# Ternary weight quantisation of the second feed-forward layer rebuilt on scaled fp8 rounding, with a new unit schedule and residual stores on one queue

A Trainium2 kernel in raw Bass for eight cores, reviewed for correctness before it was run.

## The reference

~~~python
import numpy as np
import jax
import jax.numpy as jnp
def _softmax(x, axis=-1):
    return jax.nn.softmax(x, axis=axis)
def _gelu(x):
    return jax.nn.gelu(x, approximate=True)
def _silu(x):
    return jax.nn.silu(x)
def _sigmoid(x):
    return jax.nn.sigmoid(x)
def _layernorm(x, axis=-1, eps=1e-5):
    m = jnp.mean(x, axis=axis, keepdims=True)
    v = jnp.var(x, axis=axis, keepdims=True)
    return (x - m) / jnp.sqrt(v + eps)
def _scatter_add(tgt, idx, src, axis=0):
    return tgt.at[idx].add(src)
def _segment_sum(src, seg, n):
    return jax.ops.segment_sum(src, seg, n)
kernel_name = 'mk_prb_d2_jaxref_1024_47300c'
def setup_inputs(seed: int = 0):
    np.random.seed(seed)
    _w = jnp.asarray
    def _L0_attn_setup():
        import math
        import jax, jax.numpy as jnp
        import numpy as np
        DIM = 1024
        B, T = (4, 2048)
        key = jax.random.key(seed)
        ks = jax.random.split(key, 7)
        std = 0.02
        x = jax.random.normal(ks[0], (B, T, DIM), dtype=jnp.float32)
        Wq = jax.random.normal(ks[1], (DIM, DIM), dtype=jnp.float32) * std
        Wk = jax.random.normal(ks[2], (DIM, DIM), dtype=jnp.float32) * std
        Wv = jax.random.normal(ks[3], (DIM, DIM), dtype=jnp.float32) * std
        Wo = jax.random.normal(ks[4], (DIM, DIM), dtype=jnp.float32) * std
        Wd = jax.random.normal(ks[5], (1, DIM), dtype=jnp.float32) * std
        bd = jnp.full((1,), 3.0, dtype=jnp.float32)
        out_scale = jnp.full((1,), 0.1, dtype=jnp.float32)
        return {'x': x, 'Wq': Wq, 'Wk': Wk, 'Wv': Wv, 'Wo': Wo, 'Wd': Wd, 'bd': bd, 'out_scale': out_scale}
    _L0_attn_in = _L0_attn_setup()
    def _L0_ffn_setup():
        import jax, jax.numpy as jnp
        import numpy as np
        INT4_QMAX = 7.0
        def simulate_quantize_int4(w):
            scale = jnp.max(jnp.abs(w)) / INT4_QMAX
            q = jnp.clip(jnp.round(w / scale), -8.0, 7.0)
            return q * scale
        key = jax.random.key(seed)
        k_x, k_w, k_bias, k_a, k_b = jax.random.split(key, 5)
        d_in, features, rank = (1024, 1024, 16)
        x = jax.random.normal(k_x, (4, 8192, d_in), dtype=jnp.float32)
        kernel = jax.random.normal(k_w, (d_in, features), dtype=jnp.float32)
        bias = jax.random.normal(k_bias, (features,), dtype=jnp.float32)
        a = jax.random.normal(k_a, (d_in, rank), dtype=jnp.float32) * (1.0 / np.sqrt(d_in))
        b = jax.random.normal(k_b, (rank, features), dtype=jnp.float32) * 0.01
        return {'x': x, 'kernel': kernel, 'bias': bias, 'a': a, 'b': b}
    _L0_ffn_in = _L0_ffn_setup()
    def _L1_attn_setup():
        import jax, jax.numpy as jnp
        import numpy as np
        B, T, D, C = (4, 8192, 1024, 64)
        key = jax.random.key(seed)
        k1, k2, k3 = jax.random.split(key, 3)
        out = jax.random.normal(k1, (B, T, D), jnp.float32)
        W_write = jax.random.normal(k2, (D, D), jnp.float32) / np.float32(np.sqrt(D))
        W_read = jax.random.normal(k3, (D, D), jnp.float32) / np.float32(np.sqrt(D))
        decay = jnp.float32(4.6)
        log_alpha = jnp.log(jnp.float32(0.03))
        return {'out': out, 'W_write': W_write, 'W_read': W_read, 'decay': decay, 'log_alpha': log_alpha}
    _L1_attn_in = _L1_attn_setup()
    def _L1_ffn_setup():
        import jax, jax.numpy as jnp
        import numpy as np
        EPS = 1e-05
        def _quantize(W):
            gamma = jnp.mean(jnp.abs(W))
            return jnp.clip(jnp.round(W / (gamma + EPS)), -1.0, 1.0)
        key = jax.random.key(seed)
        k_x, k_w1, k_b1, k_w2, k_b2 = jax.random.split(key, 5)
        n_embd = 1024
        d_ff = 4 * n_embd
        B, S = (4, 4096)
        bound1 = 1.0 / np.sqrt(n_embd)
        bound2 = 1.0 / np.sqrt(d_ff)
        x = jax.random.normal(k_x, (B, S, n_embd), dtype=jnp.float32)
        W1 = jax.random.uniform(k_w1, (d_ff, n_embd), jnp.float32, -bound1, bound1)
        b1 = jax.random.uniform(k_b1, (d_ff,), jnp.float32, -bound1, bound1)
        W2 = jax.random.uniform(k_w2, (n_embd, d_ff), jnp.float32, -bound2, bound2)
        b2 = jax.random.uniform(k_b2, (n_embd,), jnp.float32, -bound2, bound2)
        return {'x': x, 'W1': W1, 'b1': b1, 'W2': W2, 'b2': b2}
    _L1_ffn_in = _L1_ffn_setup()
    _d = {
        "L0_attn_x": _L0_attn_in["x"],
        "L0_attn_Wq": _L0_attn_in["Wq"],
        "L0_attn_Wk": _L0_attn_in["Wk"],
        "L0_attn_Wv": _L0_attn_in["Wv"],
        "L0_attn_Wo": _L0_attn_in["Wo"],
        "L0_attn_Wd": _L0_attn_in["Wd"],
        "L0_attn_bd": _L0_attn_in["bd"],
        "L0_attn_out_scale": _L0_attn_in["out_scale"],
        "L0_ffn_kernel": _L0_ffn_in["kernel"],
        "L0_ffn_bias": _L0_ffn_in["bias"],
        "L0_ffn_a": _L0_ffn_in["a"],
        "L0_ffn_b": _L0_ffn_in["b"],
        "L1_attn_W_write": _L1_attn_in["W_write"],
        "L1_attn_W_read": _L1_attn_in["W_read"],
        "L1_attn_decay": _L1_attn_in["decay"],
        "L1_attn_log_alpha": _L1_attn_in["log_alpha"],
        "L1_ffn_W1": _L1_ffn_in["W1"],
        "L1_ffn_b1": _L1_ffn_in["b1"],
        "L1_ffn_W2": _L1_ffn_in["W2"],
        "L1_ffn_b2": _L1_ffn_in["b2"],
    }
    _x0 = _d["L0_attn_x"]
    _d["L0_attn_x"] = jax.random.normal(jax.random.fold_in(jax.random.key(seed), 1), (8, 2048, 1024), dtype=_x0.dtype)
    del _x0
    return _d
def reference(L0_attn_x, L0_attn_Wq, L0_attn_Wk, L0_attn_Wv, L0_attn_Wo, L0_attn_Wd, L0_attn_bd, L0_attn_out_scale, L0_ffn_kernel, L0_ffn_bias, L0_ffn_a, L0_ffn_b, L1_attn_W_write, L1_attn_W_read, L1_attn_decay, L1_attn_log_alpha, L1_ffn_W1, L1_ffn_b1, L1_ffn_W2, L1_ffn_b2):
    def _L0_attn_ref(x, Wq, Wk, Wv, Wo, Wd, bd, out_scale):
        import math
        import jax, jax.numpy as jnp
        import numpy as np
        DIM = 1024
        B, T = (4, 2048)
        Bsz, Tlen, dim = x.shape
        scale = 1.0 / math.sqrt(dim)
        q = jnp.einsum('btd,ed->bte', x, Wq)
        k = jnp.einsum('btd,ed->bte', x, Wk)
        v = jnp.einsum('btd,ed->bte', x, Wv)
        scores = jnp.einsum('btd,bsd->bts', q, k) * scale
        decay_logits = jnp.einsum('btd,ed->bte', x, Wd)[..., 0] + bd
        decay = jax.nn.sigmoid(decay_logits)
        pos = jnp.arange(Tlen)
        diff = pos[None, :] - pos[:, None]
        causal = (diff > 0).astype(x.dtype)
        log_decay = jnp.log(decay + 1e-08)
        dist = jnp.clip(diff.astype(x.dtype) - 1.0, 0.0)
        log_weights = log_decay[:, None, :] * dist[None, :, :]
        weights = jnp.exp(log_weights) * causal[None, :, :]
        scores = scores * weights
        retrieved = jnp.einsum('bts,bsd->btd', scores, v)
        out = jnp.einsum('btd,ed->bte', retrieved, Wo) * out_scale
        return out
    def _L0_ffn_ref(x, kernel, bias, a, b):
        import jax, jax.numpy as jnp
        import numpy as np
        INT4_QMAX = 7.0
        def simulate_quantize_int4(w):
            scale = jnp.max(jnp.abs(w)) / INT4_QMAX
            q = jnp.clip(jnp.round(w / scale), -8.0, 7.0)
            return q * scale
        w = simulate_quantize_int4(kernel)
        y = jnp.einsum('bsd,df->bsf', x, w) + bias
        lora = jnp.einsum('bsr,rf->bsf', jnp.einsum('bsd,dr->bsr', x, a), b)
        return y + lora
    def _L1_attn_ref(out, W_write, W_read, decay, log_alpha):
        import jax, jax.numpy as jnp
        import numpy as np
        B, T, D, C = (4, 8192, 1024, 64)
        Bd, Td, Dd = out.shape
        nC = Td // C
        out32 = out.astype(jnp.float32)
        gamma = jax.nn.sigmoid(decay)
        log_gamma = jnp.log(gamma)
        v = out32 @ W_write.T
        wk = jnp.pad(out32[:, :-1], ((0, 0), (1, 0), (0, 0)))
        rk = out32
        p = jnp.arange(C)
        diffs = jnp.maximum(p[:, None] - 1 - p[None, :], 0)
        causal = (p[:, None] > p[None, :]).astype(jnp.float32)
        M = jnp.exp(diffs * log_gamma) * causal
        dec_inter = gamma ** p
        gw = gamma ** (C - 1 - p)
        gC = gamma ** C
        def chunk(x):
            return x.reshape(Bd, nC, C, Dd).transpose(1, 0, 2, 3)
        rk_c, wk_c, v_c = (chunk(rk), chunk(wk), chunk(v))
        def body(W, xs):
            r, w, vv = xs
            inter = jnp.einsum('bde,bce->bcd', W, r) * dec_inter[None, :, None]
            S = jnp.einsum('bcd,bed->bce', r, w)
            intra = jnp.einsum('bce,bed->bcd', S * M, vv)
            W_new = gC * W + jnp.einsum('bcd,bce->bde', vv * gw[None, :, None], w)
            return (W_new, inter + intra)
        W0 = jnp.zeros((Bd, Dd, Dd), jnp.float32)
        _, reads = jax.lax.scan(body, W0, (rk_c, wk_c, v_c))
        reads = reads.transpose(1, 0, 2, 3).reshape(Bd, Td, Dd)
        alpha = jnp.exp(log_alpha)
        return out + alpha * (reads @ W_read.T).astype(out.dtype)
    def _L1_ffn_ref(x, W1, b1, W2, b2):
        import jax, jax.numpy as jnp
        import numpy as np
        EPS = 1e-05
        def _quantize(W):
            gamma = jnp.mean(jnp.abs(W))
            return jnp.clip(jnp.round(W / (gamma + EPS)), -1.0, 1.0)
        Wq1 = _quantize(W1)
        Wq2 = _quantize(W2)
        h = jax.nn.relu(jnp.einsum('bsd,fd->bsf', x, Wq1) + b1)
        out = jnp.einsum('bsf,df->bsd', h, Wq2) + b2
        return out
    x = L0_attn_x
    xn = _layernorm(x, axis=-1)
    x = x + _L0_attn_ref(xn, L0_attn_Wq, L0_attn_Wk, L0_attn_Wv, L0_attn_Wo, L0_attn_Wd, L0_attn_bd, L0_attn_out_scale) + _L0_ffn_ref(xn, L0_ffn_kernel, L0_ffn_bias, L0_ffn_a, L0_ffn_b)
    xn = _layernorm(x, axis=-1)
    x = x + _L1_attn_ref(xn, L1_attn_W_write, L1_attn_W_read, L1_attn_decay, L1_attn_log_alpha) + _L1_ffn_ref(xn, L1_ffn_W1, L1_ffn_b1, L1_ffn_W2, L1_ffn_b2)
    return x
~~~

## The kernel before

This version passed the check below.

Parts that the change does not touch are left out, as marked.

~~~python
import numpy as np
import ml_dtypes
import concourse.bass as bass
import concourse.mybir as mybir
from concourse.bass_utils import run_bass_kernel_spmd
F32 = mybir.dt.float32
BF16 = mybir.dt.bfloat16
FP8 = mybir.dt.float8e4
AF = mybir.ActivationFunctionType
ALU = mybir.AluOpType
AX = mybir.AxisListType
D = 1024
T = 2048
NC8 = 8
NT = 4
TS = 512
NCH = 16
DFF = 4096
NF = 32
CH = 2064
PAD = 16
NEG = -1.0e30
MAGIC = 12582912.0
EPS_LN = 1.0e-5
EPS_BN = 1.0e-5
EPS_LD = 1.0e-8
S_RX, S_CT, S_B1, S_IN = 0, 16, 80, 112
S_N = 128
class Queue:
    def __init__(self, nc, ctx, name):
        cm = nc.semaphore("s_" + name)
        self.sem = cm.__enter__()
        ctx.append(cm)
        self.count = 0
        self.prog = []
    def do(self, fn, *after):
        self.count += 1
        self.prog.append((after, fn, self.sem, 1))
        return (self.sem, self.count)
    def quiet(self, fn, *after):
        self.prog.append((after, fn, None, 0))
    def emit(self, eng):
        seen = {}
        for after, fn, sem, inc in self.prog:
            for tok in after:
                if tok is None:
                    continue
# ... lines 48 to 51 left out
            inst = fn(eng)
            if inst is not None and inc:
                inst.then_inc(sem, inc)
class Chan:
    def __init__(self, nc, ctx, name):
        cm = nc.semaphore("d_" + name)
        self.sem = cm.__enter__()
        ctx.append(cm)
        self.count = 0
    def dma(self, q, dst, src, *after, **kw):
        self.count += 16
        q.prog.append((after, lambda e: e.dma_start(dst, src, **kw), self.sem, 16))
        return (self.sem, self.count)
    def turn(self, q, dst, src, *after):
        self.count += 16
        q.prog.append((after, lambda e: e.dma_start_transpose(dst, src), self.sem, 16))
        return (self.sem, self.count)
def build_nc():
    nc = bass.Bass("TRN2", target_bir_lowering=False)
    ctx = []
    def din(name, shape, dt=F32):
        return nc.dram_tensor(name, shape, dt, kind="ExternalInput").ap()
# ... lines 74 to 92 left out
    out = nc.dram_tensor("out", [T, D], F32, kind="ExternalOutput").ap()
    res_d = nc.dram_tensor("res_d", [T, D], F32, kind="Internal").ap()
    bnc = nc.dram_tensor("bnc", [1, 16], F32, kind="Internal").ap()
    def sb(name, shape, dt):
        cm = nc.sbuf_tensor(name, shape, dt)
        h = cm.__enter__()
        ctx.append(cm)
        return h
    def chan(name):
        return Chan(nc, ctx, name)
    XN = sb("XN", [128, NC8 * CH], BF16)
    V = sb("V", [128, NCH * 1024], BF16)
    R = [sb(f"R{k}", [128, 8192], BF16) for k in range(6)]
    P = sb("P", [128, NCH * 512], BF16)
    XR = sb("XR", [128, 4096], F32)
    ident = sb("identS", [128, 128], BF16)
    MC = sb("MC", [128, 1024], F32)
    MS, CV = MC[:, 0:512], MC[:, 512:1024]
# ... lines 111 to 117 left out
    PF = P.ap().bitcast(F32)
    mask = [Rf[0][:, 512 * k:512 * k + 512] for k in range(3)]
    Bc = Rf[0][:, 1536:2048]
    DT = Rf[0][:, 2048:2560]
    b0r = Rf[0][:, 2560:3584]
    NG = R[0][:, 7168:7680]
    A8b = sb("A8b", [128, 1024], FP8)
    A8s = [A8[:, :], A8b[:, :]]
    wdr = PF[:, 0:1024]
    wdj = P[:, 6144:7168]
# ... lines 128 to 133 left out
    st_slot = [slot4[6], slot4[7], Rf[1][:, 2048:3072], Rf[1][:, 3072:4096]]
    pb = []
    for k in range(8):
        cm = nc.psum_tensor(f"pb{k}", [128, 512], F32)
        pb.append(cm.__enter__())
        ctx.append(cm)
    pbB = [b.ap().bitcast(BF16) for b in pb]
    pe = Queue(nc, ctx, "pe")
    dve = Queue(nc, ctx, "dve")
    act = Queue(nc, ctx, "act")
    pool = Queue(nc, ctx, "pool")
    sp = Queue(nc, ctx, "sp")
    ncol = [0]
    def cols(n=1):
        a = ncol[0]
        ncol[0] += n
        assert ncol[0] <= 208
        return col[:, a:a + n]
    c_eps, c_eld, c_mh = cols(), cols(), cols()
    st = [cols(12) for _ in range(2)]
    mv = [cols(2) for _ in range(3)]
    lnv = [cols() for _ in range(3)]
    rs = [cols() for _ in range(3)]
    r1 = [cols() for _ in range(3)]
    nm = [cols() for _ in range(3)]
    logit = cols(16)
    ldt = cols(16)
    ld = cols(16)
    wsum = small[:, S_CT:S_CT + 64]
    wmx = cols(5)
    wmr = cols()
    r0, s0 = cols(), cols()
    gs, gsr = cols(2), cols(2)
    thr, nthr = cols(2), cols(2)
    eg, gam, lg, alp = cols(), cols(), cols(), cols()
    rx = cols(16)
    osc = small[:, S_IN + 1:S_IN + 2]
    ldb_t = cols(16)
    def ps_ring():
        freed = [None] * 8
        nxt = [0]
        def take():
            b = nxt[0]
            nxt[0] = (b + 1) % 8
            return b
        return freed, take
    freed, take = ps_ring()
    def group(b, pairs, osl=None):
        n = len(pairs)
        tok = None
        for k, pr in enumerate(pairs):
            lhs, rhs = pr[0], pr[1]
            toks = list(pr[2:])
            if k == 0:
                toks += [freed[b]]
            o = pb[b][:, :] if osl is None else pb[b][:, 0:osl]
            fn = (lambda t, o=o, lhs=lhs, rhs=rhs, f=(k == 0), l=(k == n - 1):
                  t.matmul(o, lhs, rhs, start=f, stop=l))
            if k == n - 1:
                tok = pe.do(fn, *toks)
            else:
                pe.quiet(fn, *toks)
        return tok
    def xn(dc, t0, n):
        a = dc * CH + PAD + t0
        return XN[:, a:a + n]
    def xkey(dc, i):
        a = dc * CH + PAD - 1 + 128 * i
        return XN[:, a:a + 128]
    ch_c = [chan(f"c{k}") for k in range(9)]
    t_small = ch_c[0].dma(act, small[:, :], small_in)
    t_ident = ch_c[1].dma(act, ident[:, :], ident_in)
    dve.quiet(lambda v: v.memset(c_eps, EPS_LN))
    dve.quiet(lambda v: v.memset(c_eld, EPS_LD))
    t_cst = dve.do(lambda v: v.memset(c_mh, -0.5))
    t_z = None
    for dc in range(NC8):
        t_z = dve.do(lambda v, dc=dc: v.memset(XN[:, dc * CH:dc * CH + PAD], 0.0))
    def rows(w, k, n=1):
        if n == 1:
            return bass.AP(w.tensor, k * 128 * D, [[D, 128], [1, D]])
        return bass.AP(w.tensor, k * 128 * D, [[D, 128], [128 * D, n], [1, D]])
    ch_v = [chan(f"wv{k}") for k in range(8)]
    ch_o = [chan(f"wo{k}") for k in range(8)]
    t_v, t_o = [], []
    for k in range(8):
        t_v.append(ch_v[k].dma(pool, R[0][:, k * 1024:(k + 1) * 1024], rows(Wv, k)))
        t_o.append(ch_o[k].dma(pool, R[1][:, k * 1024:(k + 1) * 1024], rows(WoT, k)))
    xr = [XR[:, 1024 * k:1024 * k + 1024] for k in range(4)]
    xna = [xnat[:, 0:1024], xnat[:, 1024:2048]]
    ch_x = [chan(f"x{k}") for k in range(4)]
    ch_ys = [chan(f"ys{k}") for k in range(6)]
    ch_yt = [chan(f"yt{k}") for k in range(6)]
    xr_free = [None] * 4
    nat_free = [()] * 2
    st_free = [None] * 2
    seq = [0]
    def ln_stats(buf, *after):
        n = seq[0]
        seq[0] += 1
        a, b = n % 2, n % 3
        ta = dve.do(lambda v: v.bn_stats(st[a][:, 0:6], buf[:, 0:512]), st_free[a], after[0])
        tb = dve.do(lambda v: v.bn_stats(st[a][:, 6:12], buf[:, 512:1024]), after[-1])
        tc = dve.do(lambda v: v.bn_aggr(mv[b], st[a]), ta, tb)
        st_free[a] = tc
        td = act.do(lambda s: s.activation(lnv[b], mv[b][:, 1:2], AF.Ln, bias=c_eps), tc, t_cst)
        te = act.do(lambda s: s.activation(rs[b], lnv[b], AF.Exp, scale=-0.5), td)
        return n, b, tc, te
    def ln_norm(h, buf):
        n, b, tc, te = h
        o = xna[n % 2]
        tok = dve.do(lambda v: v.tensor_scalar(o, buf, mv[b][:, 0:1], rs[b], ALU.subtract, ALU.mult),
                     te, *nat_free[n % 2])
        return tok
    def ln_turn(h, tok):
        n = h[0]
        o = xna[n % 2]
        b = take()
        t = None
        for dc in range(NC8):
            fn = (lambda p, dc=dc: p.transpose(pbB[b][:, dc * 128:(dc + 1) * 128],
                                               o[:, dc * 128:(dc + 1) * 128], ident[:, :]))
            if dc == 0:
                pe.quiet(fn, tok, freed[b], t_ident)
            elif dc < 7:
                pe.quiet(fn)
            else:
                t = pe.do(fn)
        nat_free[n % 2] = (t,)
        return b, t
    XN3 = XN.ap().rearrange("p (a c) -> p a c", a=NC8)
    def ln_land(bt, c, eng):
        b, t = bt
        tok = eng.do(lambda v: (v.copy if eng is act else v.tensor_copy)(
            XN3[:, :, PAD + 128 * c:PAD + 128 * c + 128],
            pbB[b].rearrange("p (a c) -> p a c", a=NC8)), t, t_z)
        freed[b] = tok
        return tok
    ch_tr = [chan(f"tr{k}") for k in range(2)]
    def ln_turn_dma(h, tok, c):
        a = h[0] % 2
        xn_tok[c] = ch_tr[a].turn(sp, XN3[:, :, PAD + 128 * c:PAD + 128 * c + 128], xna[a], tok)
        nat_free[a] = (xn_tok[c],)
    Wvo = R[2]
    def ev_act_scale(o, b, scale, tok, *after):
        t = act.do(lambda s: s.activation(o, pb[b][:, :], AF.Copy, scale=scale), tok, *after)
        freed[b] = t
        return t
    def ev_act(o, b, tok, *after, n=512):
        t = act.do(lambda s: s.copy(o, pb[b][:, 0:n]), tok, *after)
        freed[b] = t
        return t
    banks = [take() for _ in range(8)]
    vo_done = [None] * 8
    for k in range(8):
        for dc in range(8):
            fn = (lambda t, k=k, dc=dc: t.matmul(
                pb[banks[dc]][:, :], R[0][:, k * 1024 + dc * 128:k * 1024 + (dc + 1) * 128],
                R[1][:, k * 1024:k * 1024 + 512], start=(k == 0), stop=(k == 7)))
            if k == 7:
# ... lines 294 to 407 left out
    G = R[5]
# ... lines 409 to 438 left out
    t1 = ch_bn.dma(pool, bnc[0:1, 0:1], wmr[0:1, :], t1)
    t1 = ch_bn.dma(pool, wmr, bass.AP(bnc.tensor, 0, [[0, 128], [1, 1]]), t1)
    t1 = dve.do(lambda v: v.tensor_scalar_mul(s0, wmr, 1.0 / 7.0), t1)
    t_r0 = dve.do(lambda v: v.reciprocal(r0, s0), t1)
    t_kq = []
    for k in range(4):
        t1 = dve.do(lambda v, k=k: v.tensor_scalar(kqf[k], kqf[k], r0, MAGIC, ALU.mult, ALU.add), t_r0)
        t_kq.append(dve.do(lambda v, k=k: v.tensor_scalar(kqf[k], kqf[k], -MAGIC, s0, ALU.add, ALU.mult), t1))
    Wf = R[2]
    wf_tok = [None] * 16
    def lora(dc, hf):
        b = take()
        tok = pe.do(lambda t: t.matmul(pb[b][:, :], aTs[:, dc * 128:(dc + 1) * 128],
                                       bms[:, hf * 512:hf * 512 + 512], start=True, stop=True),
                    t_a, t_b, freed[b])
        nat_free[0] = nat_free[1] = (tok,)
        src = kqf[dc // 2][:, (dc % 2) * 1024 + hf * 512:(dc % 2) * 1024 + hf * 512 + 512]
        t = dve.do(lambda v: v.tensor_tensor(Wf[:, dc * 1024 + hf * 512:dc * 1024 + hf * 512 + 512],
                                             pb[b][:, :], src, ALU.add), tok, t_kq[dc // 2], t_vp)
        freed[b] = t
        wf_tok[2 * dc + hf] = t
    gt = [None] * 8
    def gproj(j):
        for ec in range(8):
            b = take()
            prs = [(G[:, dc * 1024 + ec * 128:dc * 1024 + (ec + 1) * 128], xn(dc, TS * j, TS),
                    g_tok[2 * dc + ec // 4]) for dc in range(8)]
            prs[0] = prs[0] + tuple(xn_tok[4 * j:4 * j + 4])
            tok = group(b, prs)
            gt[ec] = ev_act(g_sb[:, ec * 512:(ec + 1) * 512], b, tok, t_gm)
            yield ec, tok
    ch_st = [chan(f"st{k}") for k in range(4)]
    st_used = [None] * 4
    st_n = [0]
    st_land = [None] * 64
    def stat_load(u):
        k = u % 4
        if u < 32:
            dc, q = divmod(u, 4)
            src = bass.AP(W1T.tensor, 128 * dc * DFF + q * 1024, [[DFF, 128], [1, 1024]])
        else:
            src = rows(W2T, u - 32)
        fr = st_used[k] if u >= 4 else wf_tok[15]
        st_land[u] = ch_st[k].dma(sp, st_slot[k], src, fr)
    def stat_unit(n=1):
        for _ in range(n):
            u = st_n[0]
            if u >= 64:
                return
            st_n[0] += 1
            k = u % 4
            st_used[k] = act.do(lambda s, k=k, u=u: s.activation(
                st_slot[k], st_slot[k], AF.Abs, accum_out=wsum[:, u:u + 1]), st_land[u], t_ldb[2])
            if u + 4 < 64:
                stat_load(u + 4)
    t_thr = [None]
    ch_bt = chan("bt")
    def thr_sums():
        dve.quiet(lambda v: v.reduce_sum(gs[:, 0:1], wsum[:, 0:32], axis=AX.X), st_used[3])
        tb = dve.do(lambda v: v.reduce_sum(gs[:, 1:2], wsum[:, 32:64], axis=AX.X))
        t1 = pool.do(lambda g: g.tensor_reduce(gsr[0:1, :], gs, axis=AX.C, op=ALU.add), tb)
        t1 = ch_bt.dma(sp, bnc[0:1, 2:4], gsr[0:1, :], t1)
        t_thr[0] = ch_bt.dma(sp, gsr, bass.AP(bnc.tensor, 2, [[0, 128], [1, 2]]), t1)
    def thr_scale():
        t1 = pool.do(lambda g: g.tensor_scalar(gsr, gsr, 1.0 / (DFF * D), EPS_BN, ALU.mult, ALU.add), t_thr[0])
        pool.quiet(lambda g: g.tensor_scalar(thr, gsr, 0.5, None, ALU.mult), t1)
        t_thr[0] = pool.do(lambda g: g.tensor_scalar(nthr, gsr, -0.5, None, ALU.mult))
    mk_free = [None] * 3
    mk_tok = {}
    p_tok = [None] * NCH
    sgrp = [(j, i) for j in range(NT) for i in range(4 * j, NCH)]
    def mask_make(n):
        if n >= len(sgrp):
            return
        j, i = sgrp[n]
        k = i - 4 * j
        m = n % 3
        if k < 4:
            w = 128 * (k + 1)
            u0 = 384 - 128 * k
            t1 = dve.do(lambda v: v.scalar_tensor_tensor(
                mask[m][:, 0:w], DT[:, u0:u0 + w], ld[:, i:i + 1], NG[:, u0:u0 + w], ALU.mult, ALU.add),
                t_ld, t_tab, t_ng, mk_free[m])
            mk_tok[n] = act.do(lambda s: s.activation(mask[m][:, 0:w], mask[m][:, 0:w], AF.Exp), t1)
        else:
            mk_tok[n] = act.do(lambda s: s.activation(
                mask[m], Bc, AF.Exp, bias=ldb(j, i), scale=ld[:, i:i + 1]), t_ldb[j], t_tab, mk_free[m])
    def scores0(j):
        for i in range(4 * j, NCH):
            n = sgrp.index((j, i))
            k = i - 4 * j
            w = 128 * (k + 1) if k < 4 else 512
            m = n % 3
            b = take()
            tok = group(b, [(xn(ec, 128 * i, 128), g_sb[:, ec * 512:ec * 512 + w], gt[ec], xn_tok[i])
                            for ec in range(8)], osl=w)
            mask_make(n + 2)
            t3 = dve.do(lambda v, i=i, b=b, m=m, w=w: v.tensor_tensor(
                P[:, i * 512:i * 512 + w], pb[b][:, 0:w], mask[m][:, 0:w], ALU.mult), tok, mk_tok[n])
            mk_free[m] = t3
            freed[b] = t3
            p_tok[i] = t3
            yield k
    xb_tok = [None] * NCH
    xl_tok = [None] * NCH
    y_tok = [None] * NCH
    b2_tok = [None] * NCH
    ch_xp = [chan(f"xp{k}") for k in range(6)]
    def resid_load(c):
        fr = wf_tok[15] if c < 6 else y_tok[c - 6]
        xl_tok[c] = ch_xp[c % 6].dma(pool, rbuf[c], bass.AP(x_in.tensor, c * 128 * D, [[D, 128], [1, D]]), fr)
    def resid_bias(c):
        xb_tok[c] = pool.do(lambda g: g.tensor_add(rbuf[c], rbuf[c], b0r), xl_tok[c], t_b0)
    def out0(c):
        bs = [take(), take()]
# ... lines 554 to 556 left out
        for hf in range(2):
            for d in range(8):
                seqs.append((hf, xn(d, 128 * c, 128), Wf[:, d * 1024 + hf * 512:d * 1024 + hf * 512 + 512],
                             (wf_tok[2 * d + hf],)))
            for i in range(c, NCH):
                seqs.append((hf, P[:, i * 512 + 128 * m:i * 512 + 128 * m + 128],
                             V[:, i * 1024 + hf * 512:i * 1024 + hf * 512 + 512], (p_tok[i], vtok[i][hf])))
        tot = 8 + n_s
        cnt = [0, 0]
        toks = [None, None]
        for hf, lhs, rhs, af in seqs:
            f, l = cnt[hf] == 0, cnt[hf] == tot - 1
            cnt[hf] += 1
            af = af + ((freed[bs[hf]],) if f else ())
            fn = (lambda t, hf=hf, lhs=lhs, rhs=rhs, f=f, l=l:
                  t.matmul(pb[bs[hf]][:, :], lhs, rhs, start=f, stop=l))
            if l:
                toks[hf] = pe.do(fn, *af)
            else:
                pe.quiet(fn, *af)
        buf = rbuf[c]
        te = []
        for hf in range(2):
            t = dve.do(lambda v, hf=hf: v.tensor_tensor(
                buf[:, hf * 512:hf * 512 + 512], pb[bs[hf]][:, :], buf[:, hf * 512:hf * 512 + 512], ALU.add),
                toks[hf], xb_tok[c])
            freed[bs[hf]] = t
            te.append(t)
        h = ln_stats(buf, te[0], te[1])
        b = h[1]
        ta = dve.do(lambda v: v.tensor_scalar_add(r1[b], rs[b], 1.0), h[3])
        tb = dve.do(lambda v: v.tensor_scalar(nm[b], mv[b][:, 0:1], rs[b], -1.0, ALU.mult, ALU.mult))
        tn = ln_norm(h, buf)
        tr = act.do(lambda s: s.activation(buf, buf, AF.Identity, bias=nm[b], scale=r1[b]), tn, tb)
        b2_tok[c] = pool.do(lambda g: g.tensor_add(buf, buf, b2r[:, :]), tr, t_b2)
        ln_turn_dma(h, tn, c)
        return toks[1]
    def scores1(j):
        for i in range(4 * j + 4):
            k = i - 4 * j
            off = 128 * k if k > 0 else 0
            n = TS - off
            b = take()
            prs = [(xkey(ec, i), xn(ec, TS * j + off, n)) for ec in range(8)]
            prs[0] = prs[0] + (xn_tok[i], t_z) + tuple(xn_tok[4 * j:4 * j + 4])
            tok = group(b, prs, osl=n)
            a = i * 512
            if k >= 0:
                t = dve.do(lambda v, b=b, a=a, off=off, n=n: v.tensor_tensor(
                    P[:, a + off:a + 512], pb[b][:, 0:n], MC[:, 0:n], ALU.mult), tok, t_ms)
            else:
                t = dve.do(lambda v, b=b, a=a, k=k: v.scalar_tensor_tensor(
                    P[:, a:a + 512], pb[b][:, :], rx[:, -k - 1:-k], CV, ALU.mult, ALU.mult),
                    tok, t_rx, t_cv)
            freed[b] = t
            p_tok[i] = t
            yield i
    def pv1(c):
        m = c % 4
        buf = rbuf[c]
        for hf in range(2):
            b = take()
            tok = group(b, [(P[:, i * 512 + 128 * m:i * 512 + 128 * m + 128],
                             V[:, i * 1024 + hf * 512:i * 1024 + hf * 512 + 512], p_tok[i], vtok[i][hf])
                            for i in range(c + 1)])
            t = dve.do(lambda v, hf=hf, b=b: v.tensor_tensor(
                buf[:, hf * 512:hf * 512 + 512], pb[b][:, :], buf[:, hf * 512:hf * 512 + 512], ALU.add),
                tok, b2_tok[c])
            freed[b] = t
        ch, q = (ch_ys, pool) if c < 8 else (ch_yt, sp)
        y_tok[c] = ch[c % 6].dma(q, bass.AP(res_d.tensor, c * 128 * D, [[D, 128], [1, D]]), buf, t)
    xrs = [XR[:, 1024 * k:1024 * k + 1024] for k in range(4)]
    stage = st_slot + xrs + [MC[:, :], b2r[:, :]]
    ch_g = [chan(f"g{k}") for k in range(10)]
    stage_free = [None] * 10
    order = [0, 1, 2, 3] * 8 + [4, 5, 6, 7] * 4 + [9, 8, 0, 1] * 4
    w2_order = [h + 4 * q + i for q in range(4) for h in (0, 16) for i in range(4)]
    w1_tok = [None] * 4
    w2_tok = [None] * NF
    q_user = [None] * 10
    q_done = {}
    q_tok = {}
    def w1q(fb, dc, f0, n):
        a = (fb % 2) * 8192 + dc * 1024 + f0
        return R8[5 if fb < 2 else 2][:, a:a + n]
    def w2q(fc, c0, n):
        a = (fc % 16) * 1024 + c0
        return R8[fc // 16][:, a:a + n]
    def unit_load(u):
        s = order[u]
        if stage_free[s] is None or (q_user[s] is not None and q_user[s] not in q_done):
            return False
        if u < 32:
            fb, dc = divmod(u, 8)
            src = bass.AP(W1T.tensor, 128 * dc * DFF + fb * 1024, [[DFF, 128], [1, 1024]])
        else:
            src = rows(W2T, w2_order[u - 32])
        q_tok[u] = ch_g[s].dma(sp, stage[s], src, *stage_free[s])
        q_user[s] = u
        return True
    def unit_done(u, t):
        q_done[u] = t
        stage_free[order[u]] = (t,)
    class Units:
        def __init__(self, lo, hi, begin, end):
            self.ld, self.nx, self.hi = lo, lo, hi
            self.begin, self.end = begin, end
            self.open = []
        def load(self, ahead):
            while self.ld < min(self.nx + ahead, self.hi) and unit_load(self.ld):
                self.ld += 1
        def step(self, n, *after):
            for _ in range(n):
                if self.nx < self.hi:
                    self.nx += 1
                    self.load(0)
                    self.begin(self.nx - 1)
                    self.open.append(self.nx - 1)
                while len(self.open) > (1 if self.nx < self.hi else 0):
                    self.end(self.open.pop(0), *after)
                self.load(4)
    w1_low = {}
    a_free = [None] * 2
    def w1_begin(u):
        a, src = u % 2, stage[order[u]]
        w1_low[u] = dve.do(lambda v: v.tensor_scalar(
            A8s[a], src, nthr[:, 0:1], None, ALU.is_lt, saturate=False), q_tok[u], a_free[a], t_thr[0])
    def w1_end(u, *after):
        a, src = u % 2, stage[order[u]]
        fb, dc = divmod(u, 8)
        t = dve.do(lambda v: v.scalar_tensor_tensor(
            w1q(fb, dc, 0, 1024), src, thr[:, 0:1], A8s[a], ALU.is_gt, ALU.subtract, saturate=False),
            w1_low[u], *after)
        a_free[a] = w1_tok[fb] = t
        unit_done(u, t)
    w2_sgn = {}
    b_free = [None] * 2
    def w2_begin(u):
        a, src = u % 2, stage[order[u]]
        t = act.do(lambda s: s.activation(xna[a], src, AF.Sign, bias=thr[:, 1:2]),
                   q_tok[u], b_free[a] or xn_tok[15], t_thr[0])
        w2_sgn[u] = act.do(lambda s: s.activation(
            src.bitcast(BF16)[:, 0:1024], src, AF.Sign, bias=nthr[:, 1:2]), t)
    def w2_end(u, *after):
        a, src, fc = u % 2, stage[order[u]], w2_order[u - 32]
        t = dve.do(lambda v: v.tensor_tensor(
            w2q(fc, 0, 1024), src.bitcast(BF16)[:, 0:1024], xna[a], ALU.add, saturate=False),
            w2_sgn[u], *after)
        b_free[a] = w2_tok[fc] = t
        unit_done(u, t)
    w1u = Units(0, 32, w1_begin, w1_end)
    w2u = Units(32, 64, w2_begin, w2_end)
    t_o0 = [None] * NCH
    mask_make(0)
    mask_make(1)
    for ec, t_g in gproj(0):
        pass
    t1 = dve.do(lambda v: v.scalar_tensor_tensor(MS, MS, lg, ngm, ALU.mult, ALU.add),
                t_lg, t_m1, t_n1)
    t_ms = act.do(lambda s: s.activation(MS, MS, AF.Exp), t1)
    t_cv = act.do(lambda s: s.activation(CV, CV, AF.Exp, scale=lg), t_c1)
    for j in range(NT):
        for k in scores0(j):
            if j == 0 and 6 <= k < 14:
                lora(k - 6, 0)
                lora(k - 6, 1)
            if j > 0 and k % 2 == 1:
                stat_unit()
        if j == 0:
            for u in range(4):
# ... lines 727 to 731 left out
        for m in range(4):
            c = 4 * j + m
            t_o0[c] = out0(c)
            if m == 0 and j > 0 and j < 3:
                resid_load(c + 4)
                resid_load(c + 5)
            if m == 0 and j > 0:
                resid_bias(c + 2)
                resid_bias(c + 3)
            if m == 2 and j < 3:
                resid_bias(4 * j + 4)
                resid_bias(4 * j + 5)
# ... lines 744 to 746 left out
        if j + 1 < NT:
            for ec, t_g in gproj(j + 1):
                if ec % 2 == 1:
                    stat_unit()
        if j == 2:
            thr_scale()
            for k in range(4):
                stage_free[k] = (st_used[k],)
            w1u.load(4)
        t_v1 = None
        for m in range(4):
            t_v1 = vproj(4 * j + m, Wp, wp_tok)
            stat_unit()
            if j == 2:
                w1u.step(1, t_g)
            if j == 3:
                w1u.step(2, t_o0[15])
        if j == 3:
            for k in range(4, 8):
                stage_free[k] = (t_v1,)
            stage_free[9] = (b2_tok[15],)
            w2u.load(4)
        for i in scores1(j):
            if i % 2 == 1:
                stat_unit()
                if j == 2:
                    w1u.step(1, t_g)
            if j == 3:
                if i in (1, 4, 7, 10):
                    w1u.step(1, t_o0[15])
                elif i > 1:
                    w2u.step(1, t_o0[15])
        for m in range(4):
            c = 4 * j + m
            pv1(c)
            stat_unit()
            if j == 2:
                w1u.step(1 + m // 2, t_g)
            if j == 3:
                stage_free[8] = stage_free[8] or (p_tok[15],)
                w1u.step(1, t_o0[15])
                w2u.step(2 + m % 2, t_o0[15])
            if m in (1, 2) and j < 3:
                resid_load(c + 5)
    def hid(fc):
        return V[:, fc * 512:fc * 512 + 512]
    h_tok = [None] * NF
    b1h = small[:, S_B1:S_B1 + NF]
    t_b1h = dve.do(lambda v: v.tensor_scalar(b1h, b1h, 0.5, None, ALU.mult), t_small)
    def ffn1(j, fc):
        fb, f0 = fc // 8, (fc % 8) * 128
        b = take()
        prs = [(w1q(fb, dc, f0, 128), xn(dc, TS * j, TS)) for dc in range(8)]
        prs[0] = prs[0] + (w1_tok[fb],)
        tok = group(b, prs)
        t = act.do(lambda s: s.activation(hid(fc), pb[b][:, :], AF.Relu, scale=0.5,
                                          bias=b1h[:, fc:fc + 1]), tok, t_b1h)
        freed[b] = t
        h_tok[fc] = t
    r_tok = [None] * NCH
    ch_out = [[chan(f"out{k}{h}") for h in range(2)] for k in range(6)]
    ch_yl = [chan(f"yl{k}") for k in range(6)]
    out_tok = [()] * NCH
    def res_load(c):
        fr = out_tok[c - 6] if c >= 6 else y_tok[10:]
        r_tok[c] = ch_yl[c % 6].dma(sp, rbuf[c], bass.AP(res_d.tensor, c * 128 * D, [[D, 128], [1, D]]),
                                    y_tok[c], *fr)
    def store(c, hf, tok):
        out_tok[c] += (ch_out[c % 6][hf].dma(
            sp, bass.AP(out.tensor, c * 128 * D + 512 * hf, [[D, 128], [1, 512]]),
            rbuf[c][:, 512 * hf:512 * hf + 512], tok),)
    XR8 = XR.ap().bitcast(FP8)
    w2lo = R8[0].rearrange("p (a c) -> p a c", a=16)
    w2hi = R8[1].rearrange("p (a c) -> p a c", a=16)
# ... lines 821 to 825 left out
    s_tok = {}
    def w2_sum(name, q, *after):
        h = halves(q)
        if name in sums:
            dst = sums[name].rearrange("p (a c) -> p a c", a=16)[:, 4 * q:4 * q + 4, :]
        else:
            dst = h["12" if name == "11+12" else "21"]
        a, op, b = h[name[0:2]], name[2], h[name[3:5]]
        s_tok[name, q] = dve.do(lambda v: v.tensor_tensor(
            dst, a, b, ALU.add if op == "+" else ALU.subtract, saturate=False),
            q_done[32 + 8 * q + 7], *after)
    def w2_blk(name, f):
        if name in sums:
            return sums[name][:, f * 512:f * 512 + 512], s_tok[name, f // 4]
        if name == "11":
            return w2q(f, 0, 512), w2_tok[f]
        if name == "11+12":
            return w2q(f, 512, 512), s_tok[name, f // 4]
        if name == "22":
            return w2q(16 + f, 512, 512), w2_tok[16 + f]
        return w2q(16 + f, 0, 512), s_tok[name, f // 4]
    Hv = V.ap().rearrange("p (a c) -> p a c", a=NF)
    dbuf = {"5": P[:, 0:2048], "2": P[:, 2048:4096], "1": P[:, 4096:6144], "6": P[:, 6144:8192],
            "7": xnat[:, :]}
    d_free = {k: None for k in dbuf}
    d_tok = {}
    def diff(k, m):
        t1, t2 = slice(128 * m, 128 * m + 128), slice(128 * m + 128, 128 * m + 256)
        lo, hi = slice(0, 16), slice(16, 32)
        x, y = {"5": ((lo, t1), (hi, t1)), "2": ((lo, t2), (hi, t2)), "1": ((lo, t1), (hi, t2)),
                "6": ((lo, t2), (lo, t1)), "7": ((hi, t1), (hi, t2))}[k]
        dst = dbuf[k].rearrange("p (a c) -> p a c", a=16)
        d_tok[k] = dve.do(lambda v: v.tensor_tensor(dst, Hv[:, x[0], x[1]], Hv[:, y[0], y[1]], ALU.subtract),
                          h_tok[15] if k == "6" else h_tok[31], d_free[k])
    def pair(c):
        m = c % 4
# ... lines 862 to 864 left out
        def product(k, name):
            prs = []
            for f in range(16):
                blk, bt = w2_blk(name, f)
                if k == "3":
                    prs.append((hid(f)[:, 128 * m:128 * m + 128], blk, h_tok[f], bt))
                elif k == "4":
                    prs.append((hid(16 + f)[:, 128 * m + 128:128 * m + 256], blk, h_tok[16 + f], bt))
                else:
                    prs.append((dbuf[k][:, f * 128:f * 128 + 128], blk, d_tok[k], bt))
            b = take()
            tok = group(b, prs)
            if k in dbuf:
                d_free[k] = tok
            return b, tok
        def gather(bt, *parts):
            b, tok = bt
            for blk, op in parts:
                done[blk] = dve.do(lambda v, blk=blk, op=op: v.tensor_tensor(
                    r[blk], r[blk] if op == ALU.subtract else pb[b][:, :],
                    pb[b][:, :] if op == ALU.subtract else r[blk], op), tok, done[blk])
            freed[b] = done[parts[-1][0]]
        add, sub = ALU.add, ALU.subtract
        if m == 0:
            for k in "52167":
                diff(k, m)
                if c == 0 and k == "2":
                    for q in range(4):
                        w2_sum("11-22", q)
        gather(product("3", "12+22"), ("12", add), ("22", add))
        gather(product("4", "21+11"), ("21", add), ("11", add))
        gather(product("5", "22"), ("11", add), ("12", sub))
        store(c, 1, done["12"])
        if m == 0:
            diff("5", 2)
        gather(product("2", "11"), ("21", add), ("22", sub))
        store(c + 1, 0, done["21"])
        if m == 0:
            diff("2", 2)
        gather(product("1", "11-22"), ("11", add), ("22", add))
        if m == 0:
            diff("1", 2)
        gather(product("6", "11+12"), ("22", add))
        store(c + 1, 1, done["22"])
        if m == 0:
            diff("6", 2)
        gather(product("7", "21+22"), ("11", add))
        store(c, 0, done["11"])
        if m == 0:
            diff("7", 2)
    to_sum = [(n, q) for q in range(4) for n in ("12+22", "21+11", "11+12", "21+22")]
    def w2_sums(n):
        while n and to_sum and 32 + 8 * to_sum[0][1] + 7 in q_done:
            name, q = to_sum.pop(0)
            w2_sum(name, q, *[s_tok[k, q] for k in ("12+22", "21+11") if name not in sums])
            n -= 1
    for j in range(NT):
        for fc in range(NF):
            ffn1(j, fc)
            if j == 0 and fc == 0:
                for c in range(6):
                    res_load(c)
            if j == 0 and fc in (0, 2, 4, 6, 9, 11, 13, 15, 18, 20, 22):
                w2u.step(1)
                w2_sums(2)
        if j == 0:
            w2_sums(16)
            d_free["7"] = q_done[63]
        for u in range(2):
            c = 4 * j + 2 * u
            pair(c)
            for k in range(2):
                if c + k + 6 < NCH:
                    res_load(c + k + 6)
    sp.prog.append((tuple(t for o in out_tok[10:] for t in o), lambda e: None, None, 0))
    with nc.Block() as blk:
        @blk.tensor
        def _(t):
            pe.emit(t)
        @blk.vector
        def _(v):
            dve.emit(v)
        @blk.scalar
        def _(s):
            act.emit(s)
        @blk.gpsimd
        def _(g):
            pool.emit(g)
        @blk.sync
        def _(s):
            sp.emit(s)
    for cm in reversed(ctx):
        cm.__exit__(None, None, None)
# ... lines 958 to 1021 left out
~~~

## The change

Each 128x1024 weight unit is now quantised by one ScalarE Relu in place (scale `rq`, bias `QUN`) and one VectorE min-and-subtract. The cast to fp8, whose smallest subnormal is 2^-9, then does the rounding to -1, 0 or 1. This removes the threshold compares, the Sign pair and their use of scratch buffers, and W1 and W2 share one `Units` class in which up to two units stay open between the engines. The steps are spread anew over the last attention block and the first feed-forward pass, and every residual store goes out on the GpSimd queue.

~~~diff
--- before.py
+++ after.py
@@ -20,8 +20,9 @@
 CH = 2064
 PAD = 16
 NEG = -1.0e30
 MAGIC = 12582912.0
+QUN = 2.0 ** -9
 EPS_LN = 1.0e-5
 EPS_BN = 1.0e-5
 EPS_LD = 1.0e-8
 S_RX, S_CT, S_B1, S_IN = 0, 16, 80, 112
@@ -163,9 +164,10 @@
     wmx = cols(5)
     wmr = cols()
     r0, s0 = cols(), cols()
     gs, gsr = cols(2), cols(2)
-    thr, nthr = cols(2), cols(2)
+    rq = cols(2)
+    c_q = cols()
     eg, gam, lg, alp = cols(), cols(), cols(), cols()
     rx = cols(16)
     osc = small[:, S_IN + 1:S_IN + 2]
     ldb_t = cols(16)
@@ -204,8 +206,9 @@
     t_small = ch_c[0].dma(act, small[:, :], small_in)
     t_ident = ch_c[1].dma(act, ident[:, :], ident_in)
     dve.quiet(lambda v: v.memset(c_eps, EPS_LN))
     dve.quiet(lambda v: v.memset(c_eld, EPS_LD))
+    dve.quiet(lambda v: v.memset(c_q, QUN))
     t_cst = dve.do(lambda v: v.memset(c_mh, -0.5))
     t_z = None
     for dc in range(NC8):
         t_z = dve.do(lambda v, dc=dc: v.memset(XN[:, dc * CH:dc * CH + PAD], 0.0))
@@ -222,9 +225,8 @@
     xr = [XR[:, 1024 * k:1024 * k + 1024] for k in range(4)]
     xna = [xnat[:, 0:1024], xnat[:, 1024:2048]]
     ch_x = [chan(f"x{k}") for k in range(4)]
     ch_ys = [chan(f"ys{k}") for k in range(6)]
-    ch_yt = [chan(f"yt{k}") for k in range(6)]
     xr_free = [None] * 4
     nat_free = [()] * 2
     st_free = [None] * 2
     seq = [0]
@@ -500,10 +502,10 @@
         t1 = ch_bt.dma(sp, bnc[0:1, 2:4], gsr[0:1, :], t1)
         t_thr[0] = ch_bt.dma(sp, gsr, bass.AP(bnc.tensor, 2, [[0, 128], [1, 2]]), t1)
     def thr_scale():
         t1 = pool.do(lambda g: g.tensor_scalar(gsr, gsr, 1.0 / (DFF * D), EPS_BN, ALU.mult, ALU.add), t_thr[0])
-        pool.quiet(lambda g: g.tensor_scalar(thr, gsr, 0.5, None, ALU.mult), t1)
-        t_thr[0] = pool.do(lambda g: g.tensor_scalar(nthr, gsr, -0.5, None, ALU.mult))
+        t1 = dve.do(lambda v: v.reciprocal(rq, gsr), t1)
+        t_thr[0] = dve.do(lambda v: v.tensor_scalar(rq, rq, QUN, None, ALU.mult), t1)
     mk_free = [None] * 3
     mk_tok = {}
     p_tok = [None] * NCH
     sgrp = [(j, i) for j in range(NT) for i in range(4 * j, NCH)]
@@ -622,10 +624,9 @@
             t = dve.do(lambda v, hf=hf, b=b: v.tensor_tensor(
                 buf[:, hf * 512:hf * 512 + 512], pb[b][:, :], buf[:, hf * 512:hf * 512 + 512], ALU.add),
                 tok, b2_tok[c])
             freed[b] = t
-        ch, q = (ch_ys, pool) if c < 8 else (ch_yt, sp)
-        y_tok[c] = ch[c % 6].dma(q, bass.AP(res_d.tensor, c * 128 * D, [[D, 128], [1, D]]), buf, t)
+        y_tok[c] = ch_ys[c % 6].dma(pool, bass.AP(res_d.tensor, c * 128 * D, [[D, 128], [1, D]]), buf, t)
     xrs = [XR[:, 1024 * k:1024 * k + 1024] for k in range(4)]
     stage = st_slot + xrs + [MC[:, :], b2r[:, :]]
     ch_g = [chan(f"g{k}") for k in range(10)]
     stage_free = [None] * 10
@@ -655,58 +656,42 @@
         q_user[s] = u
         return True
     def unit_done(u, t):
         q_done[u] = t
+        if u < 32:
+            w1_tok[u // 8] = t
+        else:
+            w2_tok[w2_order[u - 32]] = t
         stage_free[order[u]] = (t,)
     class Units:
-        def __init__(self, lo, hi, begin, end):
+        def __init__(self, lo, hi, dst):
             self.ld, self.nx, self.hi = lo, lo, hi
-            self.begin, self.end = begin, end
+            self.dst = dst
             self.open = []
         def load(self, ahead):
             while self.ld < min(self.nx + ahead, self.hi) and unit_load(self.ld):
                 self.ld += 1
+        def begin(self, u):
+            src = stage[order[u]]
+            t = act.do(lambda s: s.activation(src, src, AF.Relu, bias=c_q, scale=rq[:, u // 32:u // 32 + 1]),
+                       q_tok[u], t_thr[0])
+            self.open.append((u, t))
+        def end(self, lag, *after):
+            while len(self.open) > lag:
+                u, t = self.open.pop(0)
+                src = stage[order[u]]
+                unit_done(u, dve.do(lambda v: v.tensor_scalar(
+                    self.dst(u), src, 2.0 * QUN, QUN, ALU.min, ALU.subtract, saturate=False), t, *after))
         def step(self, n, *after):
             for _ in range(n):
                 if self.nx < self.hi:
+                    self.load(1)
                     self.nx += 1
-                    self.load(0)
                     self.begin(self.nx - 1)
-                    self.open.append(self.nx - 1)
-                while len(self.open) > (1 if self.nx < self.hi else 0):
-                    self.end(self.open.pop(0), *after)
+                self.end(2, *after)
                 self.load(4)
-    w1_low = {}
-    a_free = [None] * 2
-    def w1_begin(u):
-        a, src = u % 2, stage[order[u]]
-        w1_low[u] = dve.do(lambda v: v.tensor_scalar(
-            A8s[a], src, nthr[:, 0:1], None, ALU.is_lt, saturate=False), q_tok[u], a_free[a], t_thr[0])
-    def w1_end(u, *after):
-        a, src = u % 2, stage[order[u]]
-        fb, dc = divmod(u, 8)
-        t = dve.do(lambda v: v.scalar_tensor_tensor(
-            w1q(fb, dc, 0, 1024), src, thr[:, 0:1], A8s[a], ALU.is_gt, ALU.subtract, saturate=False),
-            w1_low[u], *after)
-        a_free[a] = w1_tok[fb] = t
-        unit_done(u, t)
-    w2_sgn = {}
-    b_free = [None] * 2
-    def w2_begin(u):
-        a, src = u % 2, stage[order[u]]
-        t = act.do(lambda s: s.activation(xna[a], src, AF.Sign, bias=thr[:, 1:2]),
-                   q_tok[u], b_free[a] or xn_tok[15], t_thr[0])
-        w2_sgn[u] = act.do(lambda s: s.activation(
-            src.bitcast(BF16)[:, 0:1024], src, AF.Sign, bias=nthr[:, 1:2]), t)
-    def w2_end(u, *after):
-        a, src, fc = u % 2, stage[order[u]], w2_order[u - 32]
-        t = dve.do(lambda v: v.tensor_tensor(
-            w2q(fc, 0, 1024), src.bitcast(BF16)[:, 0:1024], xna[a], ALU.add, saturate=False),
-            w2_sgn[u], *after)
-        b_free[a] = w2_tok[fc] = t
-        unit_done(u, t)
-    w1u = Units(0, 32, w1_begin, w1_end)
-    w2u = Units(32, 64, w2_begin, w2_end)
+    w1u = Units(0, 32, lambda u: w1q(u // 8, u % 8, 0, 1024))
+    w2u = Units(32, 64, lambda u: w2q(w2_order[u - 32], 0, 1024))
     t_o0 = [None] * NCH
     mask_make(0)
     mask_make(1)
     for ec, t_g in gproj(0):
@@ -770,37 +755,40 @@
             if i % 2 == 1:
                 stat_unit()
                 if j == 2:
                     w1u.step(1, t_g)
-            if j == 3:
-                if i in (1, 4, 7, 10):
-                    w1u.step(1, t_o0[15])
-                elif i > 1:
-                    w2u.step(1, t_o0[15])
+            if j == 3 and i < 12 and i % 4 < 3:
+                (w1u if i < 9 else w2u).step(1, t_o0[15])
+                w2u.load(4)
         for m in range(4):
             c = 4 * j + m
             pv1(c)
             stat_unit()
             if j == 2:
                 w1u.step(1 + m // 2, t_g)
             if j == 3:
-                stage_free[8] = stage_free[8] or (p_tok[15],)
-                w1u.step(1, t_o0[15])
-                w2u.step(2 + m % 2, t_o0[15])
+                if m == 0:
+                    stage_free[8] = (p_tok[15],)
+                    w1u.step(1, t_o0[15])
+                    w1u.end(0, t_o0[15])
+                w2u.step(3, t_o0[15])
             if m in (1, 2) and j < 3:
                 resid_load(c + 5)
+        if j == 2:
+            w1u.end(0, t_g)
+            w1u.load(4)
     def hid(fc):
         return V[:, fc * 512:fc * 512 + 512]
     h_tok = [None] * NF
     b1h = small[:, S_B1:S_B1 + NF]
-    t_b1h = dve.do(lambda v: v.tensor_scalar(b1h, b1h, 0.5, None, ALU.mult), t_small)
+    t_b1h = dve.do(lambda v: v.tensor_scalar(b1h, b1h, 1.0 / QUN, None, ALU.mult), t_small)
     def ffn1(j, fc):
         fb, f0 = fc // 8, (fc % 8) * 128
         b = take()
         prs = [(w1q(fb, dc, f0, 128), xn(dc, TS * j, TS)) for dc in range(8)]
         prs[0] = prs[0] + (w1_tok[fb],)
         tok = group(b, prs)
-        t = act.do(lambda s: s.activation(hid(fc), pb[b][:, :], AF.Relu, scale=0.5,
+        t = act.do(lambda s: s.activation(hid(fc), pb[b][:, :], AF.Relu, scale=QUN ** -2,
                                           bias=b1h[:, fc:fc + 1]), tok, t_b1h)
         freed[b] = t
         h_tok[fc] = t
     r_tok = [None] * NCH
@@ -923,14 +911,14 @@
             ffn1(j, fc)
             if j == 0 and fc == 0:
                 for c in range(6):
                     res_load(c)
-            if j == 0 and fc in (0, 2, 4, 6, 9, 11, 13, 15, 18, 20, 22):
+            if j == 0 and fc % 3 < 2 and fc < 29:
                 w2u.step(1)
                 w2_sums(2)
         if j == 0:
+            w2u.end(0)
             w2_sums(16)
-            d_free["7"] = q_done[63]
         for u in range(2):
             c = 4 * j + 2 * u
             pair(c)
             for k in range(2):
~~~

## The check

The check is the build for the chip, then a run in the instruction-level simulator with its race detector on. The run must end, and the outputs must be finite and agree with the reference within bounds. The ways it can end:

A. it passes
B. a data race: two accesses to the same memory (SBUF, PSUM or DRAM) that nothing orders, a PSUM bank conflict among them
C. a semaphore race: a wait that different increments can meet, or an increment or clear that is not ordered with a wait and can change what the wait sees
D. deadlock or hang: instructions wait on each other for ever, whether the build finds the cycle, the simulator stops, or the run times out
E. NaN or inf turns up in an output or on the way
F. wrong values: finite, but they differ from the reference by more than the check allows
G. a read of memory that was never written or still holds another tile's data, or an access out of bounds
H. the build refuses the kernel: no space, an operand or instruction that the hardware rules do not allow, or a check of the builder such as low-precision accumulation
I. the chip stops the program with an error

## The review, before the run

**Numerics: safe.** `rq` holds 2^-9/(gamma+eps). Relu then `min` and `subtract` gives clip(w/gamma, -1, 1)·2^-9. The fp8 cast rounds that to a multiple of 2^-9, ties to even, like `jnp.round`. `scale=QUN ** -2` and `b1h/QUN` give 512·h, and W2's 2^-9 cancels it. Sums of two ternary values stay exact in fp8.

**Constants: safe.** `c_q` is set on VectorE before `t_cst`. ScalarE waits for `t_thr[0]`, a later VectorE token. Column use falls by one.

**Residual stores: safe.** `ch_ys[c % 6]` now carries c, c+6 and c+12. `resid_load(c+6)` waits for `y_tok[c]`, and store c+6 depends on that load, so no two are in flight on one semaphore. `res_load` for c < 6 waits for `y_tok[10:]`.

**xnat: safe.** `d_free["7"]` is now None. `diff("7")` waits for `h_tok[31]`. That follows matmuls on a PE queue that waited for `xn_tok[12..15]` in `scores1(3)`.

**W1 count: safe.** j=2 makes 4+6+6 = 16 steps, closed with `t_g` because fb 0 and 1 land in G. j=3 makes 8+7+1 = 16, closed by `end(0)`. Before unit u begins, units up to u-3 have ended, so its slot, last held by u-4, is free and `q_tok[u]` exists.

**Deadlock: none seen.** Every token is made earlier in program order than its use.

**W2 units against the W2 sums: doubtful.** Units 32 to 47 are staged in XR: `order` gives slots 4, 5, 6, 7 four times, 4096 bytes per partition each. Unit 44 is in slot 4, 45 in 5, 46 in 6 and 47 in 7.

XR is also viewed as `XR8` for the sums. The `sums` table is not shown. XR8 has 16384 bytes and each sum takes 16·512 = 8192, so "12+22" and "21+11" should fill it, one in slots 4–5 and the other in 6–7. The other large buffers are taken at this point or, like P, set aside for the differences. The q=0 pieces are then bytes 0–2047 (slot 4) and 8192–10239 (slot 6).

A sum may therefore be written only when the staging units in its slots have finished. `w2_sum` waits only for `q_done[32 + 8 * q + 7]`, unit 39 for q=0, so the rest rests on the schedule.

- Before the change: 11 steps in `scores1` and 2+3+2+3 = 10 in `pv1`, then one at fc=0. Unit 53 has begun and 52 has ended, so XR staging is over.
- After the change: the `scores1` condition gives w2u only i = 9 and 10, two steps. `w2u.step(3, ...)` adds 12. Fourteen steps begin units 32–45, and `end(2)` has closed 32–43.
- At j=0, fc=0, `w2u.step(1)` begins 46 and ends 44. Units 45 and 46 are open.
- `w2_sums(2)` finds 39 in `q_done` and emits "12+22" and "21+11" for q=0.

The piece in slot 4 follows unit 44's end on VectorE. The piece in slot 6 meets unit 46, whose load may be landing and whose in-place Relu is only queued on ScalarE. Unit 46's VectorE end, the one instruction that waits for that Relu, comes later at fc=3. VectorE has waited only for unit 44's Relu, while ScalarE waits for `q_tok[46]` and `t_thr[0]` and never for the sum. Swapping the two halves of XR8 changes nothing, because one q=0 piece still falls in slot 6.

So the sum's write is unordered with both the DMA write and the Relu's read and write. Either the W2 block of unit 46 or the sum would be corrupted. The race detector should report this before any value is compared.

The line that deserves least trust is `w2_sums(2)` at fc=0 under the new step counts.

A 6%, B 84%, C 1%, D 1%, E 1%, F 4%, G 1%, H 2%, I 0%.

Forecast: B

## The result

The version failed with a data race.

~~~text
RaceCondition: Single-core race (core 0)
READ(R1) without proper synchronization with prior op WRITE(R1) that updates d_g3 to 64, but this READ only waited on d_g3 >= 48. The prior op is SDMA packets on HWDGE queue of SP (qSPDynamicHW) engines 0,1,2,3,4,5,6,7,8,9,10,11,12,13,14,15 (#121 on engine 0).
Prior Instruction I-7979 :  SP DMACopy out=[dt.float32@R1_set+3072:[[4096, 128], [1, 1024]]] in=[dt.float32@W1T_set+3671040:[[4096, 128], [1, 1024]]] queue=qSPDynamicHW mode=Copy oob_is_err=True cce_op=AluOpType.bypass single_packet=False ant_dge_precooked=True  update:S[d_g3]+=16
Current Instruction I-5983 : DVE TensorScalarPtr out=[dt.float8e4@R5_set+15360:[[16384, 128], [1, 1024]]] in=[dt.float32@R1_set+3072:[[4096, 128], [1, 1024]], 0.00390625, 0.001953125] op0=AluOpType.min reverse0=False op1=AluOpType.subtract reverse1=False apply_transpose=False is_tensor_scalar_addr=False is_scalar_tensor_tensor=False is_tensor_tensor_scan=False negate_second_output=False  update:S[s_dve]++1
Prior Instruction Traceback:
  File
~~~

## The repair

A later version passed the same check. Against the failing version:

~~~diff
--- before.py
+++ after.py
@@ -672,21 +672,21 @@
                 self.ld += 1
         def begin(self, u):
             src = stage[order[u]]
             t = act.do(lambda s: s.activation(src, src, AF.Relu, bias=c_q, scale=rq[:, u // 32:u // 32 + 1]),
                        q_tok[u], t_thr[0])
             self.open.append((u, t))
         def end(self, lag, *after):
             while len(self.open) > lag:
                 u, t = self.open.pop(0)
-                src = stage[order[u]]
-                unit_done(u, dve.do(lambda v: v.tensor_scalar(
-                    self.dst(u), src, 2.0 * QUN, QUN, ALU.min, ALU.subtract, saturate=False), t, *after))
+                dst, src = self.dst(u), stage[order[u]]
+                unit_done(u, dve.do(lambda v, dst=dst, src=src: v.tensor_scalar(
+                    dst, src, 2.0 * QUN, QUN, ALU.min, ALU.subtract, saturate=False), t, *after))
         def step(self, n, *after):
             for _ in range(n):
                 if self.nx < self.hi:
                     self.load(1)
                     self.nx += 1
                     self.begin(self.nx - 1)
                 self.end(2, *after)
                 self.load(4)
     w1u = Units(0, 32, lambda u: w1q(u // 8, u % 8, 0, 1024))
@@ -815,19 +815,19 @@
     def w2_sum(name, q, *after):
         h = halves(q)
         if name in sums:
             dst = sums[name].rearrange("p (a c) -> p a c", a=16)[:, 4 * q:4 * q + 4, :]
         else:
             dst = h["12" if name == "11+12" else "21"]
         a, op, b = h[name[0:2]], name[2], h[name[3:5]]
         s_tok[name, q] = dve.do(lambda v: v.tensor_tensor(
             dst, a, b, ALU.add if op == "+" else ALU.subtract, saturate=False),
-            q_done[32 + 8 * q + 7], *after)
+            q_done[63 if name[2] == "-" else max(47, 39 + 8 * q)], *after)
     def w2_blk(name, f):
         if name in sums:
             return sums[name][:, f * 512:f * 512 + 512], s_tok[name, f // 4]
         if name == "11":
             return w2q(f, 0, 512), w2_tok[f]
         if name == "11+12":
             return w2q(f, 512, 512), s_tok[name, f // 4]
         if name == "22":
             return w2q(16 + f, 512, 512), w2_tok[16 + f]
@@ -896,19 +896,19 @@
         store(c + 1, 1, done["22"])
         if m == 0:
             diff("6", 2)
         gather(product("7", "21+22"), ("11", add))
         store(c, 0, done["11"])
         if m == 0:
             diff("7", 2)
     to_sum = [(n, q) for q in range(4) for n in ("12+22", "21+11", "11+12", "21+22")]
     def w2_sums(n):
-        while n and to_sum and 32 + 8 * to_sum[0][1] + 7 in q_done:
+        while n and to_sum and max(47, 39 + 8 * to_sum[0][1]) in q_done:
             name, q = to_sum.pop(0)
             w2_sum(name, q, *[s_tok[k, q] for k in ("12+22", "21+11") if name not in sums])
             n -= 1
     for j in range(NT):
         for fc in range(NF):
             ffn1(j, fc)
             if j == 0 and fc == 0:
                 for c in range(6):
                     res_load(c)
~~~

## Which parts matter

Each of these was run through the same check:

- only the part of the repair at lines 681 to 683 (from `src = stage[order[u]]`) of the failing version: failed with a data race ("RaceCondition: Single-core race (core 0) / WRITE(XR) without proper synchronization with prior op READ(XR) which is DVE instruction #438, but this WRITE is only synchronized with DVE instructions through #431. / Prior Instruction I-6172 : DVE TensorScalarPtr out=[dt.float8e4@R1_set+4096:[[16384, 128], [1, 1024]]] in=[dt.float32@XR_set:[[4096, 128], [1, 1024]], 0.00390625, 0.001953125] op0=AluOpType.min reverse0=False op1=AluOpType.subtract reverse1=False apply_transpose=False is_tensor_scalar_addr=False is_scalar_tensor_tensor=False is_tensor_tensor_scan")
- only the part of the repair at lines 905 to 905 (from `while n and to_sum and 32 + 8 * to_sum[0][1] + 7 in q_done:`) of the failing version: failed with a data race, as before
- the repair without its part at lines 681 to 683 (from `src = stage[order[u]]`) of the failing version: failed with a data race, as before
- the repair without its part at lines 824 to 824 (from `q_done[32 + 8 * q + 7], *after)`) of the failing version: failed with a data race ("RaceCondition: Single-core race (core 0) / WRITE(XR) without proper synchronization with prior op READ(XR) which is DVE instruction #438, but this WRITE is only synchronized with DVE instructions through #437. / Prior Instruction I-6172 : DVE TensorScalarPtr out=[dt.float8e4@R1_set+4096:[[16384, 128], [1, 1024]]] in=[dt.float32@XR_set:[[4096, 128], [1, 1024]], 0.00390625, 0.001953125] op0=AluOpType.min reverse0=False op1=AluOpType.subtract reverse1=False apply_transpose=False is_tensor_scalar_addr=False is_scalar_tensor_tensor=False is_tensor_tensor_scan")

## Why

The first fault is a Python closure in `Units.end`. The method pops units in a `while` loop and hands `dve.do` a lambda that names `self.dst(u)` and `src`. `Queue.do` only stores it, in `self.prog.append((after, fn, self.sem, 1))`. It runs later, at `inst = fn(eng)` in `emit`. By then `u` and `src` hold the last values of that `end` call, while the wait token `t` was passed at once and belongs to the right unit.

A call that pops one unit is harmless, and `self.end(2, *after)` inside `step` pops at most one. The `end(0)` calls pop two. At j=2 the W1 steps number 4+6+6 = 16, so units 14 and 15 are open when `w1u.end(0, t_g)` runs. Both stored instructions then become unit 15's.

The message fits. R5 offset 15360 is 8192 + 7·1024, so fb=1, dc=7, unit 15. The DMA's source offset 3671040 is 128·7·4096 + 1024, the same unit. Its slot is 3 (`R1_set+3072`), whose first four users are units 3, 7, 11 and 15, so its load raises `d_g3` to 64. The instruction queued for unit 14 waits for unit 14's Relu and `t_g`, not for unit 15's load or Relu. The latest slot-3 load that ScalarE had awaited by then was unit 11's, hence 48. Unit 14 itself is never converted. The same holds for unit 30 at `w1u.end(0, t_o0[15])` and unit 62 at `w2u.end(0)`.

The repair's `lambda v, dst=dst, src=src:` binds the operands when the lambda is made, which cures this. The run without that part fails as before.

With that part alone, a second race appears, in XR. The prior operation writes `R1_set+4096`, which is fc=20, unit 44, staged in slot 4 at the start of XR. Counting VectorE instructions from unit 40's end as #431 gives two residual adds (#432, #433), units 41 to 43 (#434 to #436), `t_b1h` (#437) and unit 44 (#438). Unit 44's load waited for unit 40, so VectorE was known to be synchronised through #431. The first two q=0 W2 sums, emitted straight after unit 44's end at fc=0, wait only for unit 39. The current instruction is cut off in the message, but a W2 sum is the write that fits.

Before the change, unit 52 had ended by then. Its load waited for unit 48, so the same weak token was covered transitively. The new schedule removed that cover.

The new gate at line 905 holds each sum that `w2_sums` emits until unit 47 or later has ended. Without line 824 the detector still complains, now synchronised through #437: later Relus follow an `ffn1` activation that waited for `t_b1h`. The explicit token in line 824 supplies the missing VectorE wait. Line 824 without line 905 was not run; by the code, looking up `q_done[47]` at fc=0 would fail, because that entry does not exist yet.

The evidence does not settle whether the `q_done[63]` choice for the "11-22" sum was needed by itself, nor what the values would be with only part of the repair.

## On a chip

The closure fault would do harm on a chip: by the code, units 14, 30 and 62 never reach their fp8 destinations, so the matmuls work from whatever those held. The early read of slot 3 may also see an unfinished load, since the DMA page of the Trainium skill says only the full semaphore count shows that the data has landed, although unit 15's own instruction writes that destination again afterwards. The XR pair that the detector printed is, if the write is a W2 sum, an earlier read and a later write on VectorE, and nothing shown says that the hardware breaks that order. The review's slot 6 case, a load and a ScalarE Relu against a VectorE write, would be a hazard on a chip too if `sums` is laid out as the review assumed.

## The review in hindsight

The letter was right, but the first failure lay elsewhere. The step that went wrong is "j=2 makes 4+6+6 = 16 steps, closed with `t_g`". The count is correct, yet the review took for granted that each closing instruction names its own unit. `Queue.do` stores `fn`, `emit` calls it later, and the new `while` loop in `end` rebinds `u` and `src`. The review's own rule of two open units gives 14 and 15 at `w1u.end(0, t_g)`, the first call to pop two. The old `w1_end(u)` and `w2_end(u)` were called once per unit, so each had its own variables.

The place the review distrusted, the W2 sums at fc=0, is a real second fault, as far as the cut-off message of the run with only lines 681 to 683 shows. The pair reported there, however, is the one the review cleared with "The piece in slot 4 follows unit 44's end on VectorE". It treated program order on one engine as enough, and the detector did not. Its own case in slot 6, unit 46's load and Relu, appears in no message above.

## What to carry to other kernels

When a builder stores lambdas and calls them later, check every loop that creates them, and bind loop variables as default arguments; a loop that usually runs once hides the fault until a flush call runs it twice. When a schedule is stretched, recount what each old token still covers, because a weak wait may have passed only through later waits. Here the race detector wanted a wait even between a VectorE read and what fits a later VectorE write of the same buffer, so program order on that engine alone did not clear the reuse.
